# A change to a kernel

A Trainium2 kernel in raw Bass. Each change is traced through the code before it is run; then its result is given, and at the end why.

## The inputs

From the reference program:

~~~python
kernel_name = 'mk_gnn_resnorm_d2_gnn_r8_c6bc2f'
~~~

The reference program's inputs, by name, type and shape:

~~~text
x: float32 [6250, 128]
src: int32 [100000]
dst: int32 [100000]
edge_attr_32: float32 [100000, 32]
edge_weight1: float32 [100000, 1]
node_vec1: float32 [6250, 1]
L0_gnn_W: float32 [128, 128]
L0_gnn_b: float32 [128]
L1_gnn_w_src: float32 [128, 128]
L1_gnn_b_src: float32 [128]
L1_gnn_w_dst: float32 [128, 128]
L1_gnn_fc_w1: float32 [32, 64]
L1_gnn_fc_b1: float32 [64]
L1_gnn_fc_w2: float32 [64, 64]
L1_gnn_fc_b2: float32 [64]
L1_gnn_fc_w3: float32 [64, 128]
L1_gnn_fc_b3: float32 [128]
L1_gnn_w_sep: float32 [128, 256]
L1_gnn_b_sep: float32 [256]
L1_gnn_alpha_dot: float32 [1, 8, 16]
L1_gnn_w_proj: float32 [128, 128]
L1_gnn_b_proj: float32 [128]
~~~

## The kernel

This version passes the check below. Parts that the changes do not touch are left out, as marked.

~~~python
import numpy as np
from contextlib import ExitStack
N_NODES, N_EDGES, C = 6250, 100000, 128
P = 128
NB = (N_NODES + P - 1) // P
NP = NB * P
GE = 512
TPG = GE // P
NG = (N_EDGES + GE - 1) // GE
EP = NG * GE
NT = EP // P
# ... lines 12 to 17 stand in the diff
CB = 7
NCH = NB // CB
CC = CB * P
H, K = 8, 16
# ... lines 22 to 30 stand in the diff
    f32, bf16, i32 = mybir.dt.float32, mybir.dt.bfloat16, mybir.dt.int32
    ALU, ACT, AX = mybir.AluOpType, mybir.ActivationFunctionType, mybir.AxisListType
    ds = bass.ds
    g_tab = nc.dram_tensor("g_tab", [NP, C], f32, kind="Internal").ap()
    ms_tab = nc.dram_tensor("ms_tab", [NP, C], f32, kind="Internal").ap()
# ... lines 36 to 38 left out
    sbuf = lambda name, shape, dt, st=top: st.enter_context(nc.sbuf_tensor(name, shape, dt))
    sem = lambda name: top.enter_context(nc.semaphore(name))
    with top:
        acc = sbuf("acc", [P, 2, NW], f32)
        g_nodes = acc[:, 1, 0:NP].rearrange("p (b c) -> p b c", c=C)
# ... lines 44 to 49 stand in the diff
        win_f = sbuf("win_f", [P, NG + 2], f32)
        last_f = sbuf("last_f", [P, NG], f32)
# ... lines 52 to 58 stand in the diff
        ident = sbuf("ident", [P, P], f32)
        dis = sbuf("dis", [P, NB], f32)
        slot_first = sbuf("slot_first", [P, 2, NG], f32)
        slot_prev = sbuf("slot_prev", [P, 2, NG], f32)
# ... lines 63 to 66 left out
        onehot = sbuf("onehot", [P, 2, TPG, WIN], f32)
# ... lines 68 to 76 left out
        w_proj = sbuf("w_proj", [P, C], f32)
        b_gcn, b_src, b_proj = (sbuf(n, [P, C], f32) for n in ("b_gcn", "b_src", "b_proj"))
# ... lines 79 to 95 stand in the diff
            h1 = sbuf("h1", [P, 2 * P], f32, st)
# ... lines 97 to 114 stand in the diff
            md_lz = sbuf("md_lz", [P, 2, C], bf16, st)
            hotT = sbuf("hotT", [P, 2, GE], bf16, st)
            msg = sbuf("msg", [P, 2, GE], f32, st)
            pre = sbuf("pre", [P, 2, GE], f32, st)
# ... lines 119 to 125 stand in the diff
            seg_max = sbuf("seg_max", [GPS * H, GE], f32, st)
            shifted = sbuf("shifted", [GPS * H, GE], f32, st)
            p_row = sbuf("p_row", [GPS * H, GE], f32, st)
            p_edge = sbuf("p_edge", [P, TPG, GPS, H], f32, st)
        ps = top.enter_context(nc.psum_tensor("psum", [P, 8, 512], f32))
        psflat = ps[:].rearrange("p b n -> p (b n)")
# ... lines 132 to 137 left out
        s_hot = sem("s_degree_onehots")
# ... lines 139 to 141 left out
        s_gtab = sem("s_g_table_stored")
# ... lines 143 to 146 left out
        s_hot1, s_sum1, s_acc1 = sem("s_onehot1"), sem("s_sum1"), sem("s_acc1")
        s_l1, s_a1, s_l2, s_a2, s_l3, s_rad = (sem(n) for n in (
            "s_mlp1", "s_silu1", "s_mlp2", "s_silu2", "s_mlp3", "s_radial"))
        s_stage, s_t1, s_xin, s_x1, s_t2, s_x1T, s_mm, s_mso, s_mdo, s_mdp, s_x1c = (sem(n) for n in (
            "s_staged", "s_sums_turned", "s_x_chunk", "s_x1_chunk", "s_x1_turned", "s_x1T",
            "s_tables_product", "s_ms_ready", "s_md_ready", "s_md_parts", "s_x1_kept"))
        s_mst, s_mdt, s_padded = sem("s_ms_table_stored"), sem("s_md_table_stored"), sem("s_md_table_padded")
        s_zero = sem("s_acc_zeroed")
        s_ln1, s_ln2 = sem("s_ln_variance"), sem("s_ln_sqrt")
        s_g2 = [sem(f"s_pass2_rows_{j}") for j in range(2)]
        s_dst2, s_md2, s_rad2 = ([sem(f"s_{n}_loaded_{j}") for j in range(2)] for n in ("dst_row", "md_rows", "radial"))
        s_hotT, s_x, s_m, s_sepa, s_sepv, s_pre, s_held, s_u, s_sc = (sem(n) for n in (
            "s_hotT", "s_msg_sum", "s_msg", "s_alpha", "s_value", "s_pre", "s_held", "s_act", "s_scores"))
        s_v, s_agg, s_accd = sem("s_weighted"), sem("s_aggregated"), sem("s_accumulated")
        s_seg, s_sccopy, s_turn, s_shift, s_exp, s_back, s_p = (sem(n) for n in (
            "s_segment_rows", "s_scores_copied", "s_scores_turned", "s_shifted", "s_exp", "s_p_turned", "s_p"))
# ... lines 163 to 170 stand in the diff
        bcast = lambda ap, n: ap.partition_broadcast(n)
        loads = [
# ... lines 173 to 176 left out
            (w_alpha[:], a["w_alpha"]), (w_value[:], a["w_value"]), (w_proj[:], a["w_proj"]),
            (b_gcn[:], a["b_gcn"].partition_broadcast(P)), (b_src[:], a["b_src"].partition_broadcast(P)),
# ... lines 179 to 184 stand in the diff
        placed += [(w2_bd[FC * t:FC * t + FC, FC * t:FC * t + FC], a["fc_w2"]) for t in range(2)]
        placed += [(a_dot[K * h:K * h + K, h:h + 1], a["alpha_dot"][K * h:K * h + K, :]) for h in range(H)]
        N_IN = 16 * (len(loads) + len(placed))
        def node_rows(tab, c):
            return tab[0:NP, :].rearrange("(b p) c -> p b c", p=P)[:, ds(c * CB, CB), :]
# ... lines 190 to 201 stand in the diff
                    for j in range(2):
                        step(b, pair * 2 + j, pair, j, *parts)
# ... lines 204 to 218 left out
        def _(sp):
# ... lines 220 to 247 left out
                    load_ea(q * 2 + (j + 2), j)
# ... lines 249 to 262 stand in the diff
            for j in range(2):
                sp.wait_ge(s_st1[j], 16 * (NG // 2))
            def load_dst(g, j):
                sp.dma_start(dst_row[:, j, :], a["dst_row"][:, ds(g * GE, GE)].partition_broadcast(P)).then_inc(s_dst2[j], 16)
# ... lines 267 to 302 left out
            sp.wait_ge(s_shift, NSB - 1)
            seg_load(NSB - 1)
            with sp.Fori(2, PPS - 1) as k:
                for j in range(2):
                    next_loads(k * 2 + (j + (NSB - 1) * GPS), j)
# ... lines 308 to 325 stand in the diff
            def gathers(tab, sems, used, copies_before):
                R = len(sems)
                def copy_list(g, n):
                    nc.gpsimd.tensor_copy(idx[:, n * TPG:(n + 1) * TPG], src_i[:, ds(g * TPG, TPG)]).then_inc(s_idx, 1)
# ... lines 330 to 349 left out
                with pool.Fori(1, NG // 4) as i:
                    step(i, False)
# ... lines 352 to 376 stand in the diff
            pool.wait_ge(s_idx, NG + 1)
            gathers(ms_tab, s_g2, s_x, NG + 1)
            pool.wait_ge(s_accd, NG)
            nc.gpsimd.memset(expand[:], 0.0).then_inc(s_p_own, 1)
            pool.wait_ge(s_p_own, 2)
# ... lines 382 to 387 stand in the diff
            pe.wait_ge(s_w0, 16)
            def xw(c, first):
# ... lines 390 to 392 left out
                for i in range(CB):
                    last = mm(psflat[:, i * P:i * P + P], xT[:, i * P:i * P + P], w_gcn[:], start=True, stop=True)
                last.then_inc(s_xw, 1)
            xw(0, True)
            with pe.Fori(1, NCH) as c:
                xw(c, False)
# ... lines 399 to 405 stand in the diff
            deg(1, 1, False, False)
            with pe.Fori(1, DEG_STEPS // 2 - 1) as q:
# ... lines 408 to 420 left out
            def group1(i, n, first):
# ... lines 422 to 437 left out
                for t in range(TPG):
                    last = mm(ps[:, 0, 0:WIN], gath[:, n, t, :], onehot[:, j, t, :], start=t == 0, stop=t == TPG - 1)
                last.then_inc(s_sum1, 1)
            for n in range(4):
                group1(0, n, True)
            with pe.Fori(1, NG // 4) as i:
# ... lines 444 to 464 stand in the diff
                pe.wait_ge(s_hotT, g + 1)
                mm(ps[:, j, :], md_hm[:, j, :], hotT[:, j, :], start=True, stop=False)
                mm(ps[:, j, :], md_lz[:, j, :], hotT[:, j, :], start=False, stop=False)
                for t in range(TPG):
                    last = mm(ps[:, j, t * P:t * P + P], gath[:, j, t, :], ident[:], is_transpose=True, start=False, stop=t == TPG - 1)
                last.then_inc(s_x, 1)
            def sep_of(g, j):
# ... lines 472 to 475 left out
                for t in range(TPG):
                    last = mm(ps[:, 3, t * P:t * P + P], msg[:, j, t * P:t * P + P], w_value[:], start=True, stop=True)
                last.then_inc(s_sepv, 1)
            def score_of(g, k, j):
                pe.wait_ge(s_u, g + 1)
                for t in range(TPG):
                    last = mm(ps[:, 4, ds(k * (TPG * H) + t * H, H)], act_a[:, j, t * P:t * P + P], a_dot[:],
                              start=True, stop=True)
                last.then_inc(s_sc, 1)
            def agg_of(g, j):
                pe.wait_ge(s_v, g + 1)
                wait_past(pe, s_accd, g)
# ... lines 488 to 494 stand in the diff
                g = b * GPS + k
# ... lines 496 to 505 left out
                if sm == 1:
                    pe.wait_ge(s_sccopy, b)
                    for t in range(TPG):
                        last = nc.tensor.transpose(ps[0:GPS * H, 6, t * P:t * P + P], scores[:, t, :], ident[:])
                    last.then_inc(s_turn, 1)
                if sm == 2:
                    pe.wait_ge(s_exp, b)
# ... lines 513 to 530 stand in the diff
            with act.Fori(0, NCH) as c:
                act.wait_ge(s_xw, c + 1)
                nc.scalar.copy(g_nodes[:, ds(c * CB, CB), :].rearrange("p b c -> p (b c)"), psflat[:, 0:CC]).then_inc(s_xw_copied, 1)
            act.wait_ge(s_deg, DEG_STEPS)
            af(dis[:], ps[:, 7, 0:NB], ACT.Sqrt, bias=1.0).then_inc(s_sqrt, 1)
            def group1(q, j, first):
# ... lines 537 to 544 left out
                af(h2[:], ps[:, 2, 0:2 * P], ACT.Silu, bias=b2_2[:]).then_inc(s_a2, 1)
            for j in range(2):
                group1(0, j, True)
# ... lines 548 to 575 stand in the diff
                wait_past(act, s_accd, g)
# ... lines 577 to 579 left out
                nc.scalar.copy(acc[:, :, ds(w + 1, WIN - 1)], sums[:, :, 1:WIN]).then_inc(s_accd, 1)
# ... lines 581 to 597 left out
            act.wait_ge(s_zero, 1)
            all_steps4(act, step4)
            for n in range(3):
# ... lines 601 to 610 stand in the diff
            tt, ts, stt = V.tensor_tensor, V.tensor_scalar, V.scalar_tensor_tensor
            own = [0]
            def chain(ins):
                own[0] += 1
                ins.then_inc(s_v_own, 1)
# ... lines 616 to 634 stand in the diff
# ... lines 635 to 638 left out
            dve.wait_ge(s_xw_copied, NCH)
            tt(g_nodes, g_nodes, dis[:].unsqueeze(2).broadcast_to([P, NB, C]), ALU.mult).then_inc(s_g, 1)
# ... lines 641 to 644 left out
            V.memset(dst_rel[:, NT:], 0.0)
# ... lines 646 to 651 stand in the diff
            ts(win_iota[:], win_f[:], part_w[:], None, ALU.add)
# ... lines 653 to 658 left out
            def radial(g, q, j):
# ... lines 660 to 663 left out
                stt(halves(mrad[:, j, :]), ps[:, 3:5, 0:2 * P], b3[:], halves(ea_row[:, j, :]), ALU.add, ALU.mult).then_inc(s_rad, 1)
            def group1(q, j, first):
                g = q * 2 + j
                if not (first and j == 0):
# ... lines 668 to 679 stand in the diff
            with dve.Fori(2, NG // 2) as q:
# ... lines 681 to 728 stand in the diff
            def hotT_of(g, q, j):
                dve.wait_ge(s_dst2[j], q * 16 + 16)
                ts(hotT[:, j, :], dst_row[:, j, :], win_iota[:, ds(g, 1)], None, ALU.is_equal).then_inc(s_hotT, 1)
            def values_of(g, place, j):
                dve.wait_ge(s_held, g + 1)
# ... lines 734 to 740 stand in the diff
                dve.wait_ge(s_seg, b * 16 + 16)
                inner = neg_edge[:, 1:GE]
                tt(inner, seg_row[:, 1:GE], seg_row[:, 0:GE - 1], ALU.not_equal).then_inc(s_sm, 1)
                dve.wait_ge(s_sm, b * 4 + 1)
                ts(inner, inner, -BIG, None, ALU.mult).then_inc(s_sm, 1)
# ... lines 746 to 755 left out
            def step4(b, k, pair, j, x, sep, sc, val, sm):
# ... lines 757 to 774 left out
                if sm == 1:
                    dve.wait_ge(s_sc, b * GPS)
                    V.tensor_copy(scores[:].rearrange("p t (g h) -> p g t h", g=GPS),
                                  ps[:, 4, 0:GPS * TPG * H].rearrange("p (g t h) -> p g t h", g=GPS, t=TPG)).then_inc(s_sccopy, 1)
# ... lines 779 to 782 left out
# ... lines 783 to 789 stand in the diff
            V.memset(chained, 0.0)
# ... lines 791 to 796 stand in the diff
            chain(tt(cont[:, n1], win_f[:, n1], last_f[:, n0], ALU.is_equal))
# ... lines 798 to 820 left out
            chain(ts(tmp, fresh, 1.0, -1.0, ALU.subtract, ALU.mult))
# ... lines 822 to 858 stand in the diff
# ... lines 859 to 863 left out
    src = np.concatenate([v["src"].astype(np.int32), np.zeros(pad, np.int32)])
    dst = np.concatenate([v["dst"].astype(np.int32), np.full(pad, NP - 1, np.int32)])
# ... lines 866 to 892 left out
~~~

## The check

Each version is built for the chip and then run in the instruction-level simulator with its race detector on. The run must end, and the outputs must be finite and agree with the reference within bounds. A version can fail by a data race, a semaphore race, a deadlock, NaN or inf, wrong values, a read of memory that it has not written, or a refusal by the build. The simulator fills memory that was never written with NaN and refuses most reads of bytes that still belong to an earlier tile.

## Change 1, to the kernel above

~~~diff
--- before.py
+++ after.py
@@ -12,6 +12,7 @@
 NSB, GPS = 14, 14
 PPS = GPS // 2
 WB = 7
+WB_ACT, WB_DVE, WB_POOL = 11, 9, 8
 WIN = 64
 HOLD, LAG = 16, 17
 NW = NP + WIN
@@ -22,9 +23,12 @@
 RAD, FC = 32, 64
 DEG_T = 14
 DEG_STEPS = NT // DEG_T
+HALF = NP // (NG // 2)
+DP = NP * 8 // P
 BIG = 1.0e30
 LN_EPS = 1e-5
-assert NSB * GPS == NG and NCH * CB == NB and DEG_STEPS * DEG_T == NT
+assert NSB * GPS == NG and NCH * CB == NB and DEG_STEPS * DEG_T == NT and HALF * (NG // 2) == NP and C % HALF == 0
+assert (WB_ACT + WB_DVE + WB_POOL) * WB == NG and DP * P == NP * 8
 def build(nc, a, out):
     import concourse.bass as bass
     from concourse import mybir
@@ -44,6 +48,7 @@
         x1_nodes = sbuf("x1_nodes", [P, NB, C], f32)
         hold = sbuf("hold", [P, HOLD, GE], f32)
         gcn_acc = hold[:].rearrange("p a b -> p (a b)")[:, 0:NW]
+        ratio8 = hold[:].rearrange("p a b -> p (a b)")
         src_i = sbuf("src_i", [P, NT + TPG], i32)
         dst_rel = sbuf("dst_rel", [P, NT + 2 * TPG], f32)
         win_i = sbuf("win_i", [P, NG + 2], i32)
@@ -52,7 +57,6 @@
         win_iota = sbuf("win_iota", [P, NG + 2], f32)
         iota_i = sbuf("iota_i", [P, P], i32)
         iota_f = sbuf("iota_f", [P, P], f32)
-        iota_b = sbuf("iota_b", [P, P], bf16)
         part_i = sbuf("part_i", [P, 1], i32)
         part_f = sbuf("part_f", [P, 1], f32)
         part_w = sbuf("part_w", [P, 1], f32)
@@ -79,17 +83,21 @@
         b1_2, b2_2, b3, b_alpha, b_alpha_half, b_value = (sbuf(n, [P, 1], f32) for n in (
             "b1_2", "b2_2", "b3", "b_alpha", "b_alpha_half", "b_value"))
         neg_edge = sbuf("neg_edge", [GPS * H, GE + 1], f32)
-        small = sbuf("small", [P, 64], f32)
+        h_to_hv = sbuf("h_to_hv", [H, P], f32)
+        bv_to_hv = sbuf("bv_to_hv", [H, P], f32)
+        hv_to_h = sbuf("hv_to_h", [P, H], f32)
+        ones_row = sbuf("ones_row", [1, P], f32)
         marks = sbuf("marks", [P, 4], f32)
         zeros = sbuf("zeros", [WIN, 3, C], bf16)
         with ExitStack() as st:
             dst_i = sbuf("dst_i", [P, NT], i32, st)
             lo_i, hi_i = (sbuf(n, [P, NT], i32, st) for n in ("lo_i", "hi_i"))
-            lo_f = sbuf("lo_f", [P, NT], f32, st)
+            lo_b = sbuf("lo_b", [P, NT], bf16, st)
+            iota_rep = sbuf("iota_rep", [P, P, DEG_T], bf16, st)
             hi_b = sbuf("hi_b", [P, NT], bf16, st)
             last_i = sbuf("last_i", [P, NG], i32, st)
-            lo_hot = sbuf("lo_hot", [P, 2, DEG_T, P], bf16, st)
-            hi_hot = sbuf("hi_hot", [P, 2, DEG_T, NB], bf16, st)
+            lo_hot = sbuf("lo_hot", [P, 2, P, DEG_T], bf16, st)
+            hi_hot = sbuf("hi_hot", [P, 2, NB, DEG_T], bf16, st)
             xT = sbuf("xT", [P, CC], f32, st)
             attr = sbuf("attr", [P, 2, P], f32, st)
             ea_row = sbuf("ea_row", [P, 2, GE], f32, st)
@@ -97,18 +105,24 @@
             h2 = sbuf("h2", [P, 2 * P], f32, st)
         with ExitStack() as st:
             stage = sbuf("stage", [P, CC], f32, st)
-            x_chunk = sbuf("x_chunk", [P, CB, C], f32, st)
             y = sbuf("y", [P, CB, C], f32, st)
-            y2 = sbuf("y2", [P, CB, C], f32, st)
-            xc = sbuf("xc", [P, CB, C], f32, st)
-            x1T = sbuf("x1T", [P, CC], f32, st)
-            ms_out = sbuf("ms_out", [P, CB, C], f32, st)
-            md_out = sbuf("md_out", [P, CB, C], f32, st)
-            md_parts = sbuf("md_parts", [P, CB, 3, C], bf16, st)
-            expand = sbuf("expand", [GPS * H, GPS, P], f32, st)
-            mrg = [sbuf(f"merge_{n}", [P, NG], f32, st) for n in range(12)]
-            mrg2 = sbuf("mrg2", [P, 2, NG], f32, st)
-            totals = sbuf("totals", [P, 2, NG], f32, st)
+            bn = sbuf("bn", [P, CB, 6], f32, st)
+            mean_var = sbuf("mean_var", [P, CB, 2], f32, st)
+            std, rstd, shift = (sbuf(n, [P, CB], f32, st) for n in ("std", "rstd", "shift"))
+            with ExitStack() as st3:
+                xc = sbuf("xc", [P, CB, C], f32, st3)
+                x1T = sbuf("x1T", [P, CC], f32, st3)
+                ms_out = sbuf("ms_out", [P, 2, CB, C], f32, st3)
+                md_rest = sbuf("md_rest", [P, CB, C], f32, st3)
+                md_parts = sbuf("md_parts", [P, 2, CB, 3, C], bf16, st3)
+            with ExitStack() as st5:
+                scaled = sbuf("scaled", [P, CC], f32, st5)
+                out_c = sbuf("out_c", [P, 2, CB, C], f32, st5)
+                expand = sbuf("expand", [GPS * H, GPS, P], f32, st5)
+                mrg = [sbuf(f"merge_{n}", [P, NG], f32, st5) for n in range(12)]
+                mrg2 = sbuf("mrg2", [P, 2, NG], f32, st5)
+                totals = sbuf("totals", [P, 2, NG], f32, st5)
+                den_p = sbuf("den_p", [P, 3, DP], f32, st5)
         with ExitStack() as st:
             dst_row = sbuf("dst_row", [P, 2, GE], i32, st)
             md_hm = sbuf("md_hm", [P, 2, C], bf16, st)
@@ -119,7 +133,7 @@
             tanh = sbuf("tanh", [P, 2, GE], f32, st)
             act_a = sbuf("act_a", [P, 2, GE], f32, st)
             wval = sbuf("wval", [P, 2, GE], f32, st)
-            wts = sbuf("wts", [P, 2, GE], f32, st)
+            wts = sbuf("wts", [P, 2, TPG, H], f32, st)
             scores = sbuf("scores", [P, TPG, GPS * H], f32, st)
             seg_row = sbuf("seg_row", [GPS * H, GE], i32, st)
             fwd = sbuf("fwd", [GPS * H, GE], f32, st)
@@ -163,8 +177,12 @@
         s_mx, s_mxe, s_me, s_tot, s_wb = (sem(n) for n in (
             "s_max_product", "s_merge_shift", "s_merge_exp", "s_totals", "s_written_back"))
         s_o, s_pr, s_y, s_out = sem("s_o"), sem("s_projected"), sem("s_y_ready"), sem("s_out_stored")
-        s_sm, s_maxes, s_ln_own, s_v_own2 = (sem(n) for n in ("s_softmax_steps", "s_group_maxima", "s_norm_steps", "s_chunk_steps"))
+        s_sm, s_maxes = sem("s_softmax_steps"), sem("s_group_maxima")
+        s_stats_seen, s_store_seen = sem("s_stats_seen"), sem("s_store_seen")
         s_slot, s_part = sem("s_slot_seen_free"), sem("s_part_steps")
+        s_norm, s_ln3, s_ysum, s_hi, s_mid, s_mdr, s_packed, s_inv, s_unpacked, s_spread, s_scaled, s_totals = (sem(n) for n in (
+            "s_norm_steps", "s_ln_scales", "s_y_summed", "s_md_high_part", "s_md_middle_part", "s_md_rest", "s_weights_packed",
+            "s_weights_inverted", "s_weights_unpacked", "s_weights_spread", "s_scaled", "s_totals_ready"))
         s_v_own, s_a_own, s_p_own = sem("s_vector_own"), sem("s_scalar_own"), sem("s_pool_own")
         block = top.enter_context(nc.Block())
         N_IN = 0
@@ -179,6 +197,7 @@
             (b_proj[:], a["b_proj"].partition_broadcast(P)),
             (b1_2[0:FC, :], a["fc_b1"]), (b1_2[FC:2 * FC, :], a["fc_b1"]),
             (b2_2[0:FC, :], a["fc_b2"]), (b2_2[FC:2 * FC, :], a["fc_b2"]),
+            (bv_to_hv[:], a["b_value"].rearrange("p o -> o p").broadcast_to([H, P])), (x1_nodes[:], a["xN"].rearrange("(b p) c -> p b c", p=P)),
             (b3[:], a["fc_b3"]), (b_alpha[:], a["b_alpha"]), (b_value[:], a["b_value"]),
         ]
         placed = [(w1_bd[RAD * t:RAD * t + RAD, t % 2, FC * (t // 2):FC * (t // 2) + FC], a["fc_w1"]) for t in range(4)]
@@ -190,12 +209,11 @@
         def wait_past(eng, sem_, n):
             if not (isinstance(n, int) and n <= 0):
                 eng.wait_ge(sem_, n)
-        def write_back(eng, copy, half):
-            with eng.Fori(0, NG // 2 // WB) as i:
+        def write_back(eng, copy, first, end):
+            with eng.Fori(first, end) as i:
+                at = [eng.value_load(win_i[0:1, ds(i * WB + n, 1)], min_val=0, max_val=NP - 1) for n in range(WB)]
                 for n in range(WB):
-                    s = i * WB + (half * (NG // 2) + n)
-                    w = eng.value_load(win_i[0:1, ds(s, 1)], min_val=0, max_val=NP - 1)
-                    copy(acc[:, :, ds(w, 1)], totals[:, :, ds(s, 1)])
+                    copy(acc[:, :, ds(at[n], 1)], totals[:, :, ds(i * WB + n, 1)])
         def all_steps4(eng, step):
             def pairs(b, first, end, *parts):
                 with eng.Fori(first, end) as pair:
@@ -249,14 +267,19 @@
             for j in range(2):
                 store1(NG - 2 + j, j)
             sp.dma_start(md_tab[NP:NW], zeros[:]).then_inc(s_padded, 16)
-            with sp.Fori(0, NCH) as c:
-                sp.wait_ge(s_stage, c + 1)
-                sp.dma_start(x_chunk[:], node_rows(a["xN"], c)).then_inc(s_xin, 16)
+            def tables(c):
                 sp.wait_ge(s_mso, c + 1)
-                sp.dma_start(node_rows(ms_tab, c), ms_out[:]).then_inc(s_mst, 16)
+                sp.sem_inc(s_store_seen, 1)
+                wait_past(sp, s_mst, c * 16)
+                sp.dma_start(node_rows(ms_tab, c), ms_out[:, ds(c % 2, 1)].rearrange("p o b c -> p (o b) c")).then_inc(s_mst, 16)
                 sp.wait_ge(s_mdp, c + 1)
+                sp.sem_inc(s_store_seen, 1)
+                wait_past(sp, s_mdt, c * 16)
                 sp.dma_start(md_tab[0:NP].rearrange("(b p) n c -> p b (n c)", p=P)[:, ds(c * CB, CB), :],
-                             md_parts[:].rearrange("p b n c -> p b (n c)")).then_inc(s_mdt, 16)
+                             md_parts[:, ds(c % 2, 1)].rearrange("p o b n c -> p (o b) (n c)")).then_inc(s_mdt, 16)
+            tables(0)
+            with sp.Fori(1, NCH) as c:
+                tables(c)
             sp.wait_ge(s_mst, 16 * NCH)
             sp.wait_ge(s_mdt, 16 * NCH)
             sp.wait_ge(s_padded, 16)
@@ -308,18 +331,36 @@
             for j in range(2):
                 sp.wait_ge(s_hotT, NG - 1 + j)
                 load_dst(NG + j, j)
-            with sp.Fori(0, NCH) as c:
+            packed = lambda ap: ap.rearrange("h (i n) -> h i n", n=DP)
+            sp.wait_ge(s_wb, 3)
+            sp.dma_start(den_p[:, 0, :], packed(acc[0:H, 1, 0:NP])).then_inc(s_packed, 16)
+            sp.wait_ge(s_inv, 1)
+            sp.dma_start(packed(acc[0:H, 1, 0:NP]), den_p[:, 1, :]).then_inc(s_unpacked, 16)
+            sp.dma_start(packed(ratio8[0:H, 0:NP]), den_p[:, 2, :]).then_inc(s_unpacked, 16)
+            def result(c):
                 sp.wait_ge(s_y, c + 1)
-                sp.dma_start(node_rows(out, c), xc[:]).then_inc(s_out, 16)
+                sp.sem_inc(s_store_seen, 1)
+                wait_past(sp, s_out, c * 16)
+                sp.dma_start(node_rows(out, c), out_c[:, ds(c % 2, 1)].rearrange("p o b c -> p (o b) c")).then_inc(s_out, 16)
+            result(0)
+            with sp.Fori(1, NCH) as c:
+                result(c)
             sp.wait_ge(s_out, 16 * NCH)
         @block.gpsimd
         def _(pool):
             for m in (w1_bd, w2_bd, a_dot, ident, marks):
+                nc.gpsimd.memset(m[:], 0.0)
+            nc.gpsimd.memset(ones_row[:], 1.0)
+            for m in (h_to_hv, hv_to_h):
                 last = nc.gpsimd.memset(m[:], 0.0)
             last.then_inc(s_p_own, 1)
             pool.wait_ge(s_p_own, 1)
             nc.gpsimd.affine_select(out=ident[:], in_=ident[:], compare_op=ALU.not_equal, fill=1.0, base=0,
                                     pattern=[[-1, P]], channel_multiplier=1)
+            nc.gpsimd.affine_select(out=h_to_hv[:].rearrange("p (h v) -> p h v", h=H), in_=h_to_hv[:].rearrange("p (h v) -> p h v", h=H),
+                                    compare_op=ALU.not_equal, fill=1.0, base=0, pattern=[[-1, H], [0, K]], channel_multiplier=1)
+            nc.gpsimd.affine_select(out=hv_to_h[:], in_=hv_to_h[:], compare_op=ALU.not_equal, fill=1.0, base=0,
+                                    pattern=[[-K, H]], channel_multiplier=1)
             nc.gpsimd.memset(zeros[:], 0.0)
             nc.gpsimd.iota(iota_i[:], pattern=[[1, P]], base=0, channel_multiplier=0)
             nc.gpsimd.iota(part_i[:], pattern=[[0, 1]], base=0, channel_multiplier=1).then_inc(s_const, 1)
@@ -352,25 +393,23 @@
             pool.wait_ge(s_in, N_IN)
             pool.wait_ge(s_gtab, 16)
             gathers(g_tab, s_g1, s_sum1, 0)
-            def parts(c, first):
-                pool.wait_ge(s_mdo, c + 1)
-                if not first:
-                    pool.wait_ge(s_mdt, c * 16)
+            def keep(c):
+                pool.wait_ge(s_x1, c + 1)
                 pool.sem_inc(s_slot, 1)
-                for n in range(3):
-                    ins = nc.gpsimd.tensor_copy(md_parts[:, :, n], md_out[:])
-                    if n == 2:
-                        ins.then_inc(s_mdp, 1)
-                        break
-                    ins.then_inc(s_part, 1)
-                    pool.wait_ge(s_part, c * 4 + (2 * n + 1))
-                    pool.sem_inc(s_slot, 1)
-                    nc.gpsimd.tensor_tensor(md_out[:], md_out[:], md_parts[:, :, n], ALU.subtract).then_inc(s_part, 1)
-                    pool.wait_ge(s_part, c * 4 + (2 * n + 2))
-                    pool.sem_inc(s_slot, 1)
-            parts(0, True)
+                nc.gpsimd.tensor_copy(x1_nodes[:, ds(c * CB, CB), :], xc[:]).then_inc(s_x1c, 1)
+            def last_part(c):
+                pool.wait_ge(s_mid, c + 1)
+                pool.sem_inc(s_slot, 1)
+                parts = lambda n: md_parts[:, ds(c % 2, 1), :, n].rearrange("p o b c -> p (o b) c")
+                nc.gpsimd.tensor_tensor(md_rest[:], md_rest[:], parts(1), ALU.subtract).then_inc(s_part, 1)
+                pool.wait_ge(s_part, c + 1)
+                pool.sem_inc(s_slot, 1)
+                nc.gpsimd.tensor_copy(parts(2), md_rest[:]).then_inc(s_mdp, 1)
+            keep(0)
             with pool.Fori(1, NCH) as c:
-                parts(c, False)
+                keep(c)
+                last_part(c - 1)
+            last_part(NCH - 1)
             pool.wait_ge(s_mst, 16 * NCH)
             for j in range(4):
                 pool.wait_ge(s_g1[j], 4 * TPG * NG)
@@ -382,6 +421,9 @@
             nc.gpsimd.affine_select(out=expand[:].rearrange("p g (h v) -> p g h v", h=H), in_=expand[:].rearrange("p g (h v) -> p g h v", h=H),
                                     compare_op=ALU.not_equal, fill=1.0, base=0,
                                     pattern=[[-H, GPS], [-1, H], [0, K]], channel_multiplier=1).then_inc(s_const, 1)
+            pool.wait_ge(s_tot, 1)
+            write_back(pool, nc.gpsimd.tensor_copy, WB_ACT + WB_DVE, WB_ACT + WB_DVE + WB_POOL)
+            nc.gpsimd.tensor_copy(marks[:, 2:3], marks[:, 3:4]).then_inc(s_wb, 1)
         @block.tensor
         def _(pe):
             mm = nc.tensor.matmul
@@ -399,7 +441,7 @@
             def deg(s, j, first, final):
                 pe.wait_ge(s_hot, s + 1)
                 for i in range(DEG_T):
-                    last = mm(ps[:, 7, 0:NB], lo_hot[:, j, i, :], hi_hot[:, j, i, :],
+                    last = mm(ps[:, 7, 0:NB], lo_hot[:, j, :, i], hi_hot[:, j, :, i],
                               start=first and i == 0, stop=final and i == DEG_T - 1)
                 last.then_inc(s_deg, 1)
             deg(0, 0, True, False)
@@ -444,21 +486,29 @@
                 for n in range(4):
                     group1(i, n, False)
             l3(NG - 1)
-            with pe.Fori(0, NCH) as c:
+            def turn_sums(c):
                 pe.wait_ge(s_stage, c + 1)
+                wait_past(pe, s_ysum, c)
                 for i in range(CB):
                     last = nc.tensor.transpose(psflat[:, i * P:i * P + P], stage[:, i * P:i * P + P], ident[:])
                 last.then_inc(s_t1, 1)
+            def tables(c):
                 pe.wait_ge(s_x1, c + 1)
                 for i in range(CB):
                     last = nc.tensor.transpose(psflat[:, 1024 + i * P:1024 + i * P + P], xc[:, i, :], ident[:])
                 last.then_inc(s_t2, 1)
                 pe.wait_ge(s_x1T, c + 1)
+                wait_past(pe, s_mdr, c)
                 for i in range(CB):
                     for n in range(2):
                         o = 2048 + 1024 * n + i * P
                         last = mm(psflat[:, o:o + P], x1T[:, i * P:i * P + P], w_sd[:, n * C:(n + 1) * C], start=True, stop=True)
                 last.then_inc(s_mm, 1)
+            turn_sums(0)
+            with pe.Fori(1, NCH) as c:
+                turn_sums(c)
+                tables(c - 1)
+            tables(NCH - 1)
             def x_of(g, q, j):
                 pe.wait_ge(s_g2[j], q * (16 * TPG) + 16 * TPG)
                 pe.wait_ge(s_md2[j], q * 32 + 32)
@@ -488,7 +538,7 @@
                 for t in range(TPG):
                     mm(ps[:, 5, 0:WIN], wval[:, j, t * P:t * P + P], onehot[:, j, t, :], start=t == 0, stop=t == TPG - 1)
                 for t in range(TPG):
-                    last = mm(ps[:, 5, WIN:2 * WIN], wts[:, j, t * P:t * P + P], onehot[:, j, t, :],
+                    last = mm(ps[0:H, 5, WIN:2 * WIN], wts[:, j, t, :], onehot[:, j, t, :],
                               start=t == 0, stop=t == TPG - 1)
                 last.then_inc(s_agg, 1)
             def step4(b, k, pair, j, x, sep, sc, val, sm):
@@ -513,18 +563,40 @@
                     for t in range(TPG):
                         last = nc.tensor.transpose(ps[:, 6, t * GPS * H:(t + 1) * GPS * H], p_row[:, t * P:t * P + P], ident[0:GPS * H, 0:GPS * H])
                     last.then_inc(s_back, 1)
-            pe.wait_ge(s_mso, NCH)
+            pe.wait_ge(s_zero, 1)
             all_steps4(pe, step4)
             pe.wait_ge(s_const, 2)
             for n, src in enumerate((max_first, max_last)):
                 for g in range(GPS):
                     last = mm(ps[:, n, g * NSB:(g + 1) * NSB], expand[:, g, :], src[:], start=True, stop=True)
             last.then_inc(s_mx, 1)
-            with pe.Fori(0, NCH) as c:
+            pe.wait_ge(s_accd, NG)
+            for n, src in enumerate((slot_first, slot_prev)):
+                last = mm(ps[:, 2, n * NG:(n + 1) * NG], h_to_hv[:], src[0:H, 1, :], start=True, stop=True)
+            last.then_inc(s_mx, 1)
+            pe.wait_ge(s_totals, 1)
+            mm(ps[0:H, 3, 0:NG], hv_to_h[:], totals[:, 1, :], start=True, stop=True).then_inc(s_mx, 1)
+            def spread(c):
+                wait_past(pe, s_o, c)
+                for n, (mat, src) in enumerate(((h_to_hv, acc[0:H, 1, :]), (bv_to_hv, ratio8[0:H, :]))):
+                    for o in range(0, CC, 512):
+                        w = min(512, CC - o)
+                        last = mm(psflat[:, 1024 * n + o:1024 * n + o + w], mat[:], src[:, ds(c * CC + o, w)], start=True, stop=True)
+                last.then_inc(s_spread, 1)
+            def project(c):
                 pe.wait_ge(s_o, c + 1)
+                wait_past(pe, s_ysum, c + NCH)
                 for i in range(CB):
-                    last = mm(psflat[:, 1024 + i * P:1024 + i * P + P], stage[:, i * P:i * P + P], w_proj[:], start=True, stop=True)
+                    o = 2048 + i * P
+                    mm(psflat[:, o:o + P], ones_row[:], b_proj[0:1, :], start=True, stop=False)
+                    last = mm(psflat[:, o:o + P], stage[:, i * P:i * P + P], w_proj[:], start=False, stop=True)
                 last.then_inc(s_pr, 1)
+            pe.wait_ge(s_unpacked, 32)
+            spread(0)
+            with pe.Fori(1, NCH) as c:
+                spread(c)
+                project(c - 1)
+            project(NCH - 1)
         @block.scalar
         def _(act):
             af = nc.scalar.activation
@@ -548,28 +620,46 @@
             with act.Fori(1, NG // 2) as q:
                 for j in range(2):
                     group1(q, j, False)
-            def ln_sqrt(n):
-                act.wait_ge(s_ln1, n)
-                nc.scalar.sqrt(small[:, 8:8 + CB], small[:, 0:CB]).then_inc(s_ln2, 1)
+            def normalise(n, dst, sem_):
+                act.wait_ge(s_ln1, n + 1)
+                nc.scalar.sqrt(std[:], rstd[:]).then_inc(s_ln2, 1)
+                act.wait_ge(s_ln3, n + 1)
+                for i in range(CB):
+                    last = af(dst(i), y[:, i, :], ACT.Identity, bias=shift[:, i:i + 1], scale=rstd[:, i:i + 1])
+                last.then_inc(sem_, 1)
             act.wait_ge(s_acc1, NG)
-            def chunk3(c, first):
-                if not first:
-                    act.wait_ge(s_x1, c)
+            def norm3(c):
+                wait_past(act, s_t1, c)
                 nc.scalar.copy(stage[:], gcn_acc[:, ds(c * CC, CC)]).then_inc(s_stage, 1)
-                ln_sqrt(c + 1)
+            def norm3b(c):
+                wait_past(act, s_x1c, c)
+                wait_past(act, s_t2, c)
+                normalise(c, lambda i: xc[:, i, :], s_x1)
+            def tables_x1T(c):
                 act.wait_ge(s_t2, c + 1)
-                if not first:
-                    act.wait_ge(s_mm, c)
+                wait_past(act, s_mm, c)
                 nc.scalar.copy(x1T[:], psflat[:, 1024:1024 + CC]).then_inc(s_x1T, 1)
-                act.wait_ge(s_x1, c + 1)
-                nc.scalar.copy(x1_nodes[:, ds(c * CB, CB), :], xc[:]).then_inc(s_x1c, 1)
+            def tables_parts(c, early):
+                parts = lambda n: md_parts[:, ds(c % 2, 1), :, n].rearrange("p o b c -> p (o b) c")
                 act.wait_ge(s_mm, c + 1)
-                if not first:
-                    act.wait_ge(s_mdp, c)
-                nc.scalar.copy(md_out[:], psflat[:, 3072:3072 + CC].rearrange("p (b c) -> p b c", c=C)).then_inc(s_mdo, 1)
-            chunk3(0, True)
-            with act.Fori(1, NCH) as c:
+                if not early:
+                    act.wait_ge(s_mdt, (c - 1) * 16)
+                nc.scalar.copy(parts(0), psflat[:, 3072:3072 + CC].rearrange("p (b c) -> p b c", c=C)).then_inc(s_hi, 1)
+                act.wait_ge(s_mdr, c + 1)
+                nc.scalar.copy(parts(1), md_rest[:]).then_inc(s_mid, 1)
+            norm3(0)
+            norm3b(0)
+            def chunk3(c, early):
+                norm3(c)
+                tables_x1T(c - 1)
+                norm3b(c)
+                tables_parts(c - 1, early)
+            for c in (1, 2):
+                chunk3(c, True)
+            with act.Fori(3, NCH) as c:
                 chunk3(c, False)
+            tables_x1T(NCH - 1)
+            tables_parts(NCH - 1, False)
             def accumulate(g):
                 w = act.value_load(win_i[0:1, ds(g, 1)], min_val=0, max_val=NP - 1)
                 act.wait_ge(s_agg, g + 1)
@@ -601,10 +691,16 @@
                 act.wait_ge(s_mxe, n + 1)
                 af(mrg[9 + n][:], mrg[9 + n][:], ACT.Exp).then_inc(s_me, 1)
             act.wait_ge(s_tot, 1)
-            write_back(act, nc.scalar.copy, 1)
-            nc.scalar.copy(marks[:, 2:3], marks[:, 3:4]).then_inc(s_wb, 1)
-            with act.Fori(0, NCH) as c:
-                ln_sqrt(c + (NCH + 1))
+            write_back(act, nc.scalar.copy, 0, WB_ACT)
+            nc.scalar.copy(marks[:, 0:1], marks[:, 3:4]).then_inc(s_wb, 1)
+            def norm5(c, early):
+                if not early:
+                    act.wait_ge(s_out, (c - 1) * 16)
+                normalise(c + NCH, lambda i: out_c[:, ds(c % 2, 1), i, :], s_y)
+            for c in range(2):
+                norm5(c, True)
+            with act.Fori(2, NCH) as c:
+                norm5(c, False)
         @block.vector
         def _(dve):
             V = nc.vector
@@ -616,19 +712,18 @@
                 dve.wait_ge(s_v_own, own[0])
             dve.wait_ge(s_const, 1)
             dve.wait_ge(s_in0, 16)
-            V.tensor_copy(iota_b[:], iota_i[:])
+            V.tensor_copy(iota_rep[:], iota_i[:].unsqueeze(2).broadcast_to([P, P, DEG_T]))
             V.tensor_copy(iota_f[:], iota_i[:])
             ts(lo_i[:], dst_i[:], P - 1, None, ALU.bitwise_and)
             chain(ts(hi_i[:], dst_i[:], 7, None, ALU.arith_shift_right))
             V.tensor_copy(hi_b[:], hi_i[:])
-            chain(V.tensor_copy(lo_f[:], lo_i[:]))
+            chain(V.tensor_copy(lo_b[:], lo_i[:]))
             def hots(s, j, first):
                 if not first:
                     dve.wait_ge(s_deg, s - 1)
-                for i in range(DEG_T):
-                    ts(lo_hot[:, j, i, :], iota_b[:], lo_f[:, ds(s * DEG_T + i, 1)], None, ALU.is_equal)
-                tt(hi_hot[:, j], iota_b[:, 0:NB].unsqueeze(1).broadcast_to([P, DEG_T, NB]),
-                   hi_b[:, ds(s * DEG_T, DEG_T)].unsqueeze(2).broadcast_to([P, DEG_T, NB]), ALU.is_equal).then_inc(s_hot, 1)
+                tiles = lambda z, n: z[:, ds(s * DEG_T, DEG_T)].unsqueeze(1).broadcast_to([P, n, DEG_T])
+                tt(lo_hot[:, j], iota_rep[:], tiles(lo_b, P), ALU.is_equal)
+                tt(hi_hot[:, j], iota_rep[:, 0:NB], tiles(hi_b, NB), ALU.is_equal).then_inc(s_hot, 1)
             for j in range(2):
                 hots(j, j, True)
             with dve.Fori(1, DEG_STEPS // 2) as q:
@@ -646,6 +741,7 @@
             V.tensor_copy(dst_rel[:, 0:NT], dst_i[:])
             ts(b_alpha_half[:], b_alpha[:], 0.5, None, ALU.mult)
             ts(a_dot[:], a_dot[:], 0.4, None, ALU.mult)
+            tt(bv_to_hv[:], bv_to_hv[:], h_to_hv[:], ALU.mult)
             chain(V.memset(neg_edge[:], -BIG))
             chain(ts(part_w[0:WIN, :], part_f[0:WIN, :], 0.0, None, ALU.add))
             chain(ts(part_w[WIN:P, :], part_f[WIN:P, :], float(WIN), None, ALU.subtract))
@@ -668,12 +764,26 @@
                     radial(g - 1, q - 1 + j, 1 - j)
                 w = dve.value_load(win_i[0:1, ds(g, 1)], min_val=0, max_val=NP - 1)
                 wait_past(dve, s_acc1, g)
+                prepare(q, j)
                 dve.wait_ge(s_sum1, g + 1)
                 window = gcn_acc[:, ds(w, WIN)]
                 tt(window, window, ps[:, 0, 0:WIN], ALU.add).then_inc(s_acc1, 1)
                 make_onehot(g + 2, j).then_inc(s_hot1, 1)
             for j in range(2):
                 make_onehot(j, j).then_inc(s_hot1, 1)
+            def clear(q):
+                V.tensor_copy(acc[:, :, ds(q * HALF, HALF)], marks[:, 3:4].unsqueeze(2).broadcast_to([P, 2, HALF]))
+            def prepare(q, j):
+                cols = lambda z, n: z[:, ds(n * HALF, HALF)]
+                x1_flat = x1_nodes[:].rearrange("p b c -> p (b c)")
+                if j == 0:
+                    bias = b_gcn[:, ds(q % (C // HALF) * HALF, HALF)]
+                    tt(cols(x1_flat, q), cols(x1_flat, q), bias, ALU.add)
+                    if not (isinstance(q, int) and q == 0):
+                        clear(q - 1)
+                else:
+                    stt(cols(x1_flat, q), cols(acc[:, 1, :], q), dis[:, ds(q // (C // HALF), 1)], cols(x1_flat, q), ALU.mult, ALU.add)
+            dve.wait_ge(s_gtab, 16)
             for q in range(2):
                 for j in range(2):
                     group1(q, j, q == 0)
@@ -681,48 +791,57 @@
                 for j in range(2):
                     group1(q, j, False)
             radial(NG - 1, NG // 2 - 1, 1)
-            stat = small[:, 16:16 + CB]
-            s_lo = s_ln_own
-            def layer_norm(base, n, res):
-                V.tensor_reduce(stat, y[:], AX.X, ALU.add).then_inc(s_lo, 1)
-                dve.wait_ge(s_lo, base + 1)
-                ts(stat, stat, 1.0 / C, None, ALU.mult).then_inc(s_lo, 1)
-                dve.wait_ge(s_lo, base + 2)
-                tt(y[:], y[:], stat.unsqueeze(2).broadcast_to([P, CB, C]), ALU.subtract).then_inc(s_lo, 1)
-                dve.wait_ge(s_lo, base + 3)
-                tt(y2[:], y[:], y[:], ALU.mult).then_inc(s_lo, 1)
-                dve.wait_ge(s_lo, base + 4)
-                V.tensor_reduce(small[:, 0:CB], y2[:], AX.X, ALU.add).then_inc(s_lo, 1)
-                dve.wait_ge(s_lo, base + 5)
-                ts(small[:, 0:CB], small[:, 0:CB], 1.0 / C, LN_EPS, ALU.mult, ALU.add).then_inc(s_ln1, 1)
+            dve.wait_ge(s_acc1, NG)
+            V.memset(acc[:, :, NP - HALF:NW], 0.0)
+            def statistics(n):
+                dve.wait_ge(s_norm, n * 4 + 1)
+                for i in range(CB):
+                    last = V.bn_stats(bn[:, i, :], y[:, i, :])
+                last.then_inc(s_norm, 1)
+                dve.wait_ge(s_norm, n * 4 + 2)
+                dve.sem_inc(s_stats_seen, 1)
+                for i in range(CB):
+                    last = V.bn_aggr(mean_var[:, i, :], bn[:, i, :])
+                last.then_inc(s_norm, 1)
+                dve.wait_ge(s_norm, n * 4 + 3)
+                ts(rstd[:], mean_var[:, :, 1], LN_EPS, None, ALU.add).then_inc(s_ln1, 1)
+            def scales(n):
                 dve.wait_ge(s_ln2, n + 1)
-                V.reciprocal(small[:, 24:24 + CB], small[:, 8:8 + CB]).then_inc(s_lo, 1)
-                dve.wait_ge(s_lo, base + 6)
-                return tt(res, y[:], small[:, 24:24 + CB].unsqueeze(2).broadcast_to([P, CB, C]), ALU.mult)
-            def chunk3(c, first):
-                base = c * 9
+                V.reciprocal(rstd[:], std[:]).then_inc(s_norm, 1)
+                dve.wait_ge(s_norm, n * 4 + 4)
+                stt(shift[:], mean_var[:, :, 0], -1.0, rstd[:], ALU.mult, ALU.mult).then_inc(s_ln3, 1)
+            def norm3(c):
                 dve.wait_ge(s_t1, c + 1)
-                tt(y[:], psflat[:, 0:CC].rearrange("p (b c) -> p b c", c=C), g_nodes[:, ds(c * CB, CB), :], ALU.add).then_inc(s_lo, 1)
-                dve.wait_ge(s_lo, base + 1)
-                tt(y[:], y[:], dis[:, ds(c * CB, CB)].unsqueeze(2).broadcast_to([P, CB, C]), ALU.mult).then_inc(s_lo, 1)
-                dve.wait_ge(s_xin, c * 16 + 16)
-                tt(x_chunk[:], x_chunk[:], b_gcn[:].unsqueeze(1).broadcast_to([P, CB, C]), ALU.add).then_inc(s_lo, 1)
-                dve.wait_ge(s_lo, base + 3)
-                tt(y[:], y[:], x_chunk[:], ALU.add).then_inc(s_v_own2, 1)
-                dve.wait_ge(s_v_own2, c + 1)
-                if not first:
-                    dve.wait_ge(s_x1c, c)
-                    dve.wait_ge(s_t2, c)
-                layer_norm(base + 3, c, xc[:]).then_inc(s_x1, 1)
+                wait_past(dve, s_x1, c)
+                for i in range(CB):
+                    last = stt(y[:, i, :], psflat[:, i * P:i * P + P], dis[:, ds(c * CB + i, 1)],
+                               x1_nodes[:, ds(c * CB + i, 1), :].rearrange("p o c -> p (o c)"), ALU.mult, ALU.add)
+                last.then_inc(s_norm, 1)
+                dve.wait_ge(s_norm, c * 4 + 1)
+                V.tensor_copy(marks[:, 1:2], marks[:, 3:4]).then_inc(s_ysum, 1)
+                statistics(c)
+                scales(c)
+            def tables3(c, early):
                 dve.wait_ge(s_mm, c + 1)
-                if not first:
-                    dve.wait_ge(s_mst, c * 16)
-                tt(ms_out[:], psflat[:, 2048:2048 + CC].rearrange("p (b c) -> p b c", c=C),
+                if not early:
+                    dve.wait_ge(s_mst, (c - 1) * 16)
+                tt(ms_out[:, ds(c % 2, 1)].rearrange("p o b c -> p (o b) c"), psflat[:, 2048:2048 + CC].rearrange("p (b c) -> p b c", c=C),
                    b_src[:].unsqueeze(1).broadcast_to([P, CB, C]), ALU.add).then_inc(s_mso, 1)
-            chunk3(0, True)
-            with dve.Fori(1, NCH) as c:
-                chunk3(c, False)
-            V.memset(acc[:], 0.0).then_inc(s_zero, 1)
+                dve.wait_ge(s_hi, c + 1)
+                wait_past(dve, s_mdp, c)
+                tt(md_rest[:], psflat[:, 3072:3072 + CC].rearrange("p (b c) -> p b c", c=C),
+                   md_parts[:, ds(c % 2, 1), :, 0].rearrange("p o b c -> p (o b) c"), ALU.subtract).then_inc(s_mdr, 1)
+            norm3(0)
+            for c in (1, 2):
+                norm3(c)
+                tables3(c - 1, True)
+            with dve.Fori(3, NCH) as c:
+                norm3(c)
+                tables3(c - 1, False)
+            tables3(NCH - 1, False)
+            dve.wait_ge(s_mso, NCH)
+            dve.wait_ge(s_mdr, NCH)
+            V.memset(ps[:, 5, WIN:2 * WIN], 0.0).then_inc(s_zero, 1)
             dve.wait_ge(s_mdt, 16 * NCH)
             dve.wait_ge(s_mst, 16 * NCH)
             V.memset(md_lz[WIN:P], 0.0)
@@ -734,7 +853,7 @@
                 wait_past(dve, s_agg, g - 1)
                 make_onehot(g, j)
                 weights = p_edge[:, :, ds(place, 1), :].rearrange("p t o h -> p t (o h)").unsqueeze(3).broadcast_to([P, TPG, H, K])
-                V.tensor_copy(wts[:, j, :].rearrange("p (t h v) -> p t h v", t=TPG, h=H), weights)
+                V.tensor_copy(wts[:, j], p_edge[:, :, ds(place, 1), :].rearrange("p t o h -> p t (o h)"))
                 tt(wval[:, j, :].rearrange("p (t h v) -> p t h v", t=TPG, h=H),
                    hold[:, ds(g % HOLD, 1), :].rearrange("p o (t h v) -> p (o t) h v", t=TPG, h=H), weights, ALU.mult).then_inc(s_v, 1)
             def maxima_of(b):
@@ -783,7 +902,7 @@
             all_steps4(dve, step4)
             cont, single, chained, fresh, m_f, m_l, m_tot, tmp, m_lt, e_first, e_last, e_chain = (m[:] for m in mrg)
             dve.wait_ge(s_accd, NG)
-            dve.wait_ge(s_mx, 1)
+            dve.wait_ge(s_mx, 2)
             n1 = slice(1, NG)
             n0 = slice(0, NG - 1)
             V.memset(cont, 0.0)
@@ -791,6 +910,8 @@
             V.memset(m_lt, -BIG)
             V.memset(e_last, 0.0)
             chain(V.memset(e_chain, 0.0))
+            V.tensor_copy(slot_first[:, 1, :], ps[:, 2, 0:NG])
+            V.tensor_copy(slot_prev[:, 1, :], ps[:, 2, NG:2 * NG])
             V.tensor_copy(m_f.rearrange("p (b g) -> p g b", g=GPS), ps[:, 0, 0:NG].rearrange("p (g b) -> p g b", b=NSB))
             V.tensor_copy(m_l.rearrange("p (b g) -> p g b", g=GPS), ps[:, 1, 0:NG].rearrange("p (g b) -> p g b", b=NSB))
             tt(single, win_f[:, 0:NG], last_f[:], ALU.is_equal)
@@ -822,37 +943,39 @@
             for n in range(2):
                 chain(tt(mrg2[:, n, :], totals[:, n, :], tmp, ALU.mult))
                 chain(V.tensor_tensor_scan(totals[:, n, ::-1], fresh[:, ::-1], mrg2[:, n, ::-1], 0.0, ALU.mult, ALU.add))
-            V.memset(marks[:, 0:1], 0.0).then_inc(s_tot, 1)
+            V.memset(fresh[:, 0:1], 0.0).then_inc(s_totals, 1)
+            dve.wait_ge(s_mx, 3)
+            V.tensor_copy(totals[0:H, 1, :], ps[0:H, 3, 0:NG]).then_inc(s_tot, 1)
             dve.wait_ge(s_tot, 1)
-            write_back(dve, V.tensor_copy, 0)
-            V.tensor_copy(marks[:, 1:2], marks[:, 0:1]).then_inc(s_wb, 1)
-            dve.wait_ge(s_wb, 2)
-            def chunk5(c, first):
-                base = c * 11 + 9 * NCH
-                lo = c * CC
-                num, den = acc[:, 0, ds(lo, CC)], acc[:, 1, ds(lo, CC)]
-                if not first:
-                    dve.wait_ge(s_pr, c)
-                    dve.wait_ge(s_y, c)
-                t0, t1 = y2[:].rearrange("p b c -> p (b c)"), y[:].rearrange("p b c -> p (b c)")
-                stt(t0, den, b_value[:], num, ALU.mult, ALU.add).then_inc(s_lo, 1)
-                ts(t1, den, 1e-16, None, ALU.add).then_inc(s_lo, 1)
-                dve.wait_ge(s_lo, base + 2)
-                V.reciprocal(t1, t1).then_inc(s_lo, 1)
-                dve.wait_ge(s_lo, base + 3)
-                tt(stage[:], t0, t1, ALU.mult).then_inc(s_o, 1)
+            write_back(dve, V.tensor_copy, WB_ACT, WB_ACT + WB_DVE)
+            V.tensor_copy(marks[:, 1:2], marks[:, 3:4]).then_inc(s_wb, 1)
+            dve.wait_ge(s_packed, 16)
+            chain(ts(den_p[:, 2, :], den_p[:, 0, :], 1e-16, None, ALU.add))
+            chain(V.reciprocal(den_p[:, 1, :], den_p[:, 2, :]))
+            tt(den_p[:, 2, :], den_p[:, 0, :], den_p[:, 1, :], ALU.mult).then_inc(s_inv, 1)
+            def weigh5(c):
+                dve.wait_ge(s_spread, c + 1)
+                tt(scaled[:], psflat[:, 0:CC], acc[:, 0, ds(c * CC, CC)], ALU.mult).then_inc(s_scaled, 1)
+            def add5(c):
+                wait_past(dve, s_pr, c)
+                dve.wait_ge(s_scaled, c + 1)
+                tt(stage[:], psflat[:, 1024:1024 + CC], scaled[:], ALU.add).then_inc(s_o, 1)
+            def norm5(c):
                 dve.wait_ge(s_pr, c + 1)
-                dve.wait_ge(s_o, c + 1)
-                tt(y[:], psflat[:, 1024:1024 + CC].rearrange("p (b c) -> p b c", c=C), x1_nodes[:, ds(c * CB, CB), :], ALU.add).then_inc(s_lo, 1)
-                dve.wait_ge(s_lo, base + 4)
-                tt(y[:], y[:], b_proj[:].unsqueeze(1).broadcast_to([P, CB, C]), ALU.add).then_inc(s_lo, 1)
-                dve.wait_ge(s_lo, base + 5)
-                if not first:
-                    dve.wait_ge(s_out, c * 16)
-                layer_norm(base + 5, c + NCH, xc[:]).then_inc(s_y, 1)
-            chunk5(0, True)
+                wait_past(dve, s_y, c)
+                tt(y[:], psflat[:, 2048:2048 + CC].rearrange("p (b c) -> p b c", c=C), x1_nodes[:, ds(c * CB, CB), :], ALU.add).then_inc(s_norm, 1)
+                dve.wait_ge(s_norm, c * 4 + (NCH * 4 + 1))
+                V.tensor_copy(marks[:, 1:2], marks[:, 3:4]).then_inc(s_ysum, 1)
+                statistics(c + NCH)
+            weigh5(0)
+            add5(0)
             with dve.Fori(1, NCH) as c:
-                chunk5(c, False)
+                weigh5(c)
+                norm5(c - 1)
+                add5(c)
+                scales(c + (NCH - 1))
+            norm5(NCH - 1)
+            scales(2 * NCH - 1)
 def kernel(**inputs):
     import concourse.bacc as bacc
     from concourse import mybir
~~~

### Trace

1. The diff, in order.
- Constants: WB_ACT/WB_DVE/WB_POOL, HALF, DP and two asserts.
- Buffers: `ratio8` (view of `hold`); `iota_b` and `small` dropped; `h_to_hv`, `bv_to_hv`, `hv_to_h`, `ones_row`, `lo_b`, `iota_rep` added; hot tiles transposed; nested st3/st5; `den_p`, `scaled`, `out_c`; `wts` cut to H columns.
- Semaphores: s_norm, s_ln3, s_ysum, s_hi, s_mid, s_mdr, s_packed, s_inv, s_unpacked, s_spread, s_scaled, s_totals.
- Loads: `bv_to_hv`, and `x1_nodes` from xN. `write_back` is split over three engines.
- SP: double-buffered stores and pack/unpack DMAs. Pool: selectors, `keep`, `last_part`, write-back.
- PE: strided degree operands, skewed chunk loop, 8-row weight sums, head spread/collapse, bias matmul.
- ACT: `normalise`. DVE: `prepare`, bn statistics, new chunk code.

2. Constants. NG = 196, NB = 49, NP = 6272, NCH = 7. HALF = 6272/98 = 64 and 128 % 64 = 0. DP = 392 and 392·128 = 50176 = 6272·8. (11+9+8)·7 = 196. Write-back slots are 0..76, 77..139 and 140..195. All asserts hold.

3. Space. Phase 5 holds stage 3584, y 3584, about 308 for statistics, scaled 3584, out_c 7168, expand 7168, merge buffers 9408, mrg2 and totals 3136, den_p 4704: about 42.6 KB. The old middle phase held eight buffers of 3584 B or more besides its merge buffers, over 50 KB. Persistent growth is about 1 KB net, and `wts` shrinks pass 2 by 3840 B. Space closes.

4. Degrees. `iota_rep` is written before two `chain` waits, so it and `lo_i` are complete before the hot tiles. Values 0..127 are exact in bf16. `lo_hot[:, j, :, i]` has one partition dimension and step 14 elements, legal for PE. Each buffer still waits `s_deg, s - 1`. Same sums.

5. `prepare`. Is a column cleared before its last read? At q=0, j=0 bias goes to columns 0..63 of `x1_nodes`; j=1 adds `acc[:,1]*dis[0]`. At q=1, j=0 `clear(0)` runs after `wait_past(dve, s_acc1, 2)`, and the g=1 add that raises it follows the `stt`. At q=97, `clear(96)`; then `dve.wait_ge(s_acc1, NG)` and `memset(acc[:, :, NP - HALF:NW])` cover 6208 to the end. `dis` column q//2 and bias half q%2 match the flat layout. The g_tab store is covered by `dve.wait_ge(s_gtab, 16)`. The DVE wait on the `x1_nodes` load would lie in omitted lines; `b_alpha`, used above, comes through the same load list.
The result is dis·(sum+g)+b+x once `norm3` adds `psum*dis`. Same formula.

6. Middle phase, possible cycle? ACT: stage 0, normalise 0, stage 1 (t1≥1), x1T 0 (t2≥1), normalise 1 (x1c≥1), parts 0. DVE: norm 0, norm 1 (t1≥2, x1≥1), tables3(0). PE: turn 0, turn 1 (stage≥2, ysum≥1), tables 0 (x1≥1, x1T≥1), turn 2 (stage≥3). Stage 3 follows ACT's `mdr≥1`, which DVE raises after norm 1; norm 1 needs only turn 1 and ACT normalise 1, both earlier. Pool does keep 1 then last_part 0; keep 1 needs x1≥2, raised before mid 1. The last trip is c=6 with tails for 6. No cycle.

7. Overwrites there. `y`, `rstd`, `shift` and `mean_var` are rewritten after `s_x1≥c`. `xc` waits for both readers, x1c and t2. `md_rest` waits mdp≥c; ACT reads it before `s_mid` lets Pool subtract. `ms_out` chunk 2 waits mst≥16, chunk 0's store; SP waits each earlier count before issuing, so increments do not mix. `md_parts` chunk 2 waits `(c - 1) * 16` = 16 likewise. Closed.
Banks: turns use 0/1, x1 turns 2/3, products 4–7. DVE reads 6/7 only after ACT's `s_hi`; PE rewrites 4–7 after `s_mdr≥c`, which also follows DVE's `ms_out` read. The two-engine bank collision of the Trainium skill's "PSUM — Partial Sum Buffer" is avoided.

8. Statistics counts. For n: y gives 4n+1, bn_stats 4n+2, bn_aggr 4n+3, reciprocal 4n+4. Phase 5 starts at 28 and waits c·4+29. `sqrt` reads variance plus epsilon, then the reciprocal; shift is −mean·rstd. Correct.

9. Entry to pass 2. DVE waits mso and mdr at 7 before zeroing bank 5 columns 64..127; PE waits s_zero. Aggregates write partitions 0..7, and ACT reads all rows. Is anything unwritten? The memset supplies rows 8..127. The first matmul starts its group; bits are set over the quadrant but inactive rows' data stay untouched, and nothing later in pass 2 writes those rows in this range. They remain zero. The wval group in columns 0..63 has finished before the second start clears bits. Pool's last `last_part` follows every keep, and its mdp leads to the mdt wait, so aliased `xc` and `md_parts` are free.

10. Merge. `h_to_hv` is one where p=h for all v; `hv_to_h` where p=16h. Spreading slots uses bank 2, columns 0..391, after s_accd≥196. DVE waits mx≥2 before overwriting PE's inputs. Collapse waits s_totals, and the copy into `totals[0:H, 1]` waits mx≥3. Rows 8..127 of the denominator keep finite values but later consumers read `acc[0:H, 1, :]` only. Expand aliases tanh/act_a/wval, whose last readers precede s_accd 196.

11. Pack. SP waits s_wb≥3, one per engine. The SBUF-side view is `h i n`: heads are dim 0, later steps stay inside the row, as "DMA: Bandwidth & Descriptors" in the Trainium skill requires. Does [8,16,392] pair with [128,392]? Element counts and order agree (partition 16h+i); whether the builder demands equal ranks is not printed. The inverse passes two `chain` waits; `s_unpacked≥32` is the complete total of two DMAs. Empty nodes give 1e16 times a zero numerator, finite.

12. Final loop. PE: spread 0, spread 1 (o≥1), project 0 (o≥1, ysum≥7), spread 2 (o≥2). DVE: weigh 0, add 0, weigh 1 (spread≥2), norm 0 (pr≥1), add 1, scales. No cycle. `scaled` is rewritten after spread c, which itself waited for add c−1. Banks 0–3 and 4/5 are separated by s_o and s_ysum. The bias matmul starts each 128-column group and the projection adds immediately; a later start clears bits, not finished data. `out_c` chunk 2 waits s_out≥16.

13. Activation output `out_c[:, ds(c % 2, 1), i, :]` is [P,1,C] against [P,C]. Counts and walk order match, and the engine takes step/count pairs. The Trainium skill does not say whether a size-one dimension is refused; this stays a builder risk.

14. Weighing. No certain ordering, value or memory fault was found. The riskiest new access is the clearing of `acc` beneath `g_nodes`, closed by `wait_past(dve, s_acc1, g)`. Remaining doubt is over the two shape pairings in steps 11 and 13. The forecast is a pass.

Verdict before the run: it passes the check (chance of passing: 73 in 100).

### Result

The version passed the check.

## Why change 1 passed

A near version failed with a semaphore race:

~~~text
SemaphoreRace: Activation (I-5992) waits for semaphore $146 s_md_table_stored >= 16, which can be met by SP (I-199) (incremented it to 16) and also by SP (I-199) (incremented it to 32): on hardware the wait may pass after either.
~~~

From that version to this one (the hunks that bear on the fault; 2 others are left out):

~~~diff
--- before.py
+++ after.py
@@ -179,5 +179,5 @@
         s_o, s_pr, s_y, s_out = sem("s_o"), sem("s_projected"), sem("s_y_ready"), sem("s_out_stored")
         s_sm, s_maxes = sem("s_softmax_steps"), sem("s_group_maxima")
-        s_stats_seen = sem("s_stats_seen")
+        s_stats_seen, s_store_seen = sem("s_stats_seen"), sem("s_store_seen")
         s_slot, s_part = sem("s_slot_seen_free"), sem("s_part_steps")
         s_norm, s_ln3, s_ysum, s_hi, s_mid, s_mdr, s_packed, s_inv, s_unpacked, s_spread, s_scaled, s_totals = (sem(n) for n in (
@@ -268,10 +268,17 @@
                 store1(NG - 2 + j, j)
             sp.dma_start(md_tab[NP:NW], zeros[:]).then_inc(s_padded, 16)
-            with sp.Fori(0, NCH) as c:
+            def tables(c):
                 sp.wait_ge(s_mso, c + 1)
+                sp.sem_inc(s_store_seen, 1)
+                wait_past(sp, s_mst, c * 16)
                 sp.dma_start(node_rows(ms_tab, c), ms_out[:, ds(c % 2, 1)].rearrange("p o b c -> p (o b) c")).then_inc(s_mst, 16)
                 sp.wait_ge(s_mdp, c + 1)
+                sp.sem_inc(s_store_seen, 1)
+                wait_past(sp, s_mdt, c * 16)
                 sp.dma_start(md_tab[0:NP].rearrange("(b p) n c -> p b (n c)", p=P)[:, ds(c * CB, CB), :],
                              md_parts[:, ds(c % 2, 1)].rearrange("p o b n c -> p (o b) (n c)")).then_inc(s_mdt, 16)
+            tables(0)
+            with sp.Fori(1, NCH) as c:
+                tables(c)
             sp.wait_ge(s_mst, 16 * NCH)
             sp.wait_ge(s_mdt, 16 * NCH)
@@ -331,7 +338,12 @@
             sp.dma_start(packed(acc[0:H, 1, 0:NP]), den_p[:, 1, :]).then_inc(s_unpacked, 16)
             sp.dma_start(packed(ratio8[0:H, 0:NP]), den_p[:, 2, :]).then_inc(s_unpacked, 16)
-            with sp.Fori(0, NCH) as c:
+            def result(c):
                 sp.wait_ge(s_y, c + 1)
+                sp.sem_inc(s_store_seen, 1)
+                wait_past(sp, s_out, c * 16)
                 sp.dma_start(node_rows(out, c), out_c[:, ds(c % 2, 1)].rearrange("p o b c -> p (o b) c")).then_inc(s_out, 16)
+            result(0)
+            with sp.Fori(1, NCH) as c:
+                result(c)
             sp.wait_ge(s_out, 16 * NCH)
         @block.gpsimd
~~~

The easiest place to break was a double-buffered store whose single semaphore also releases a buffer. For chunk 2 the Activation queue waits `s_mdt, (c - 1) * 16`, that is 16, before refilling `md_parts` slot 0. Only the store of chunk 0 should meet that wait.

In the near version SP waited only for `s_mdp` before each store, so the stores of chunks 0 and 1 could both be in flight on `s_mdt`. The message says just this: the wait for `>= 16` can be met by the increment to 16 and also by the one to 32, both from the looped SP store I-199.

The passing version adds `wait_past(sp, s_mdt, c * 16)` before the store. Chunk 1's store is issued only at 16, so every increment of one store precedes those of the next. The same lines guard `s_mst` and `s_out`. The message names only `s_mdt`, so faults there are likely, not run.

The rule comes from the message and from the Trainium skill on DMA, which states that two DMAs in flight on one semaphore can let a wait pass before the earlier data has landed. What `s_store_seen` adds is not shown by any run, since its `sem_inc` came in together with the waits.

The trace in hindsight. The forecast was right. Step 7 decided it: "SP waits each earlier count before issuing, so increments do not mix". The final step ranked the clearing of `acc` as riskiest instead, and step 12 closed `out_c` on `s_out≥16` without naming SP's wait.

Step 3 is false in "eight buffers of 3584 B or more besides its merge buffers": there were ten, eight of exactly 3584 B plus `md_parts` (5376 B) and `expand` (7168 B). The total, 53,760 B with the merge buffers, still exceeds 50 KB. That step also left out `iota_rep`.

Step 5 rested on an omitted wait for the `x1_nodes` load. The pass settles the builder doubts over shapes in steps 11 and 13; it settles nothing about a chip.

To carry over. When stores become double-buffered but share one semaphore, check that the next store's increments are ordered after the previous store's full count, as by a wait on the issuing queue, or after the engine's wait for that count; otherwise that wait for the older store can be met by the newer one.
